# A change to a kernel

A Trainium2 kernel in raw Bass for eight cores. Each change is traced through the code before it is run; then its result is given, and at the end why.

## The inputs

The reference program's inputs, by name, type and shape, before any split over the cores:

~~~text
L0_attn_x: float32 [16, 2048, 1024]
L0_attn_conv_w: float32 [1024, 7]
L0_attn_norm1_w: float32 [1024]
L0_attn_norm2_w: float32 [1024]
L0_attn_Wdecay: float32 [1024, 1024]
L0_attn_bdecay: float32 [1024]
L0_attn_Wgate: float32 [1024, 1024]
L0_attn_bgate: float32 [1024]
L0_attn_state_scale: float32 []
L0_attn_Wk: float32 [1024, 256]
L0_attn_M: float32 [256, 256]
L0_attn_Wmem: float32 [256, 1024]
L0_attn_mem_scale: float32 []
L0_attn_Wc: float32 [3072, 1024]
L0_attn_bc: float32 [1024]
L0_attn_Wup: float32 [1024, 4096]
L0_attn_Wg: float32 [1024, 4096]
L0_attn_Wdown: float32 [4096, 1024]
L0_ffn_gate_W: float32 [1024, 8]
L0_ffn_W1: float32 [8, 1024, 512]
L0_ffn_b1: float32 [8, 512]
L0_ffn_W2: float32 [8, 512, 1024]
L0_ffn_b2: float32 [8, 1024]
L0_ffn_Ws1: float32 [1024, 512]
L0_ffn_bs1: float32 [512]
L0_ffn_Ws2: float32 [512, 1024]
L0_ffn_bs2: float32 [1024]
L0_ffn_route_scale: float32 []
~~~

## The kernel

This version passes the check below. Parts that the changes do not touch are left out, as marked.

~~~python
import numpy as np
from collections import Counter
from contextlib import ExitStack
import concourse.bass as bass
import concourse.mybir as mybir
from concourse.bass_utils import run_bass_kernel_spmd
F32 = mybir.dt.float32
BF16 = mybir.dt.bfloat16
I32 = mybir.dt.int32
AF = mybir.ActivationFunctionType
ALU = mybir.AluOpType
AX = mybir.AxisListType
P = 128
T = 2048
NSEQ = 2
D = 1024
DC = D // P
FT = 512
NF = T // FT
NTILE = T // P
TPF = FT // P
DM = 256
DF = 4096
E = 8
H = 512
HP = 8
NT = NSEQ * NTILE
NB = NSEQ * NF
# ... lines 29 to 31 left out
KB = 1024
TJ = NTILE * 2 + 7
NJ = NSEQ * TJ
TJ4 = (TJ + 3) // 4 * 4
SB0 = 16512
ROUTE_AT = 4
ROUTE_STEPS = 15
RANK_AT = ROUTE_AT + 3
TOK_AT = ROUTE_AT + ROUTE_STEPS
# ... lines 41 to 46 stand in the diff
class Waits:
# ... lines 48 to 50 left out
    def wait_ge(self, sem, value):
        if value > self.seen.get(sem.name, 0):
            self.eng.wait_ge(sem, value)
            self.seen[sem.name] = value
# ... lines 55 to 57 left out
        self.sem = sem
        self.n = 0
    def step(self, inst):
        self.n += 1
        inst.then_inc(self.sem, 1)
    def sync(self):
        if self.n:
            self.w.wait_ge(self.sem, self.n)
class Region:
    def __init__(self, nc, base):
        self.nc = nc
        self.at = base
    def take(self, name, shape, dt=F32):
        size = 2 if dt == BF16 else 4
        n = size * int(np.prod(shape[1:]))
        t = self.nc.alloc_sbuf_tensor_at(name, list(shape), dt, offset=self.at)
        self.at += (n + 31) // 32 * 32
        assert self.at <= 229344, (name, self.at)
        return t
def build():
    nc = bass.Bass("TRN2", target_bir_lowering=False)
    def din(name, shape, dt=F32):
        return nc.dram_tensor(name, list(shape), dt, kind="ExternalInput").ap()
    x_in = din("x", [NSEQ, T, D])
    y_out = nc.dram_tensor("y", [NSEQ, T, D], F32, kind="ExternalOutput").ap()
# ... lines 83 to 95 left out
    def scratch(name, shape, dt):
        return nc.dram_tensor(name, shape, dt, kind="Internal").ap()
    scr_w = scratch("scr_w", [NCH, P, 4096], BF16)
    scr_h2T = scratch("scr_h2T", [NB, P, DC, FT], BF16)
    scr_mix = scratch("scr_mix", [NSEQ, T, D], F32)
    scr_x1 = scratch("scr_x1", [NSEQ, T, D], F32)
# ... lines 102 to 108 stand in the diff
    tri_i = const("tri_i", np.triu(np.ones((P, P)), 1))
    pcol_i = const("pcol_i", np.arange(P).reshape(P, 1))
# ... lines 111 to 117 stand in the diff
        def sem(name):
            return es.enter_context(nc.semaphore(name))
        keep = Region(nc, SB0)
        eye_f = keep.take("eye_f", [P, P])
# ... lines 122 to 125 left out
        consts = keep.take("consts", [P, 8])
        n1w = keep.take("n1w", [P, DC]); n2w = keep.take("n2w", [P, DC])
        bd_c = keep.take("bdcol", [P, DC]); bg_c = keep.take("bgcol", [P, DC])
        cw_c = keep.take("cwcol", [P, DC * 7])
# ... lines 130 to 135 stand in the diff
        mvz = keep.take("mvz", [P, TPF, 2]); rz = keep.take("rz", [P, TPF])
        mvx = keep.take("mvx", [P, TPF, 2]); rx = keep.take("rx", [P, TPF])
        ve = keep.take("ve", [P, 2, TPF]); neghalf = keep.take("neghalf", [P, TPF])
        at_gt = keep.at
# ... lines 140 to 151 stand in the diff
        G2 = [keep.take(f"G2_{s}", [P, NTILE, 1]) for s in range(NSEQ)]
        SL1 = [keep.take(f"SL1_{s}", [P, NTILE], I32) for s in range(NSEQ)]
        SL2 = [keep.take(f"SL2_{s}", [P, NTILE], I32) for s in range(NSEQ)]
        TE = [keep.take(f"TE{s}", [P, TJ4], I32) for s in range(NSEQ)]
# ... lines 156 to 163 left out
        ab.at = max(ab.at, top + 50 * KB)
        at_wc = ab.at
        Wc1V = ab.take("Wc1V", [P, DC, D], BF16); Wc2V = ab.take("Wc2V", [P, DC, D], BF16)
        at_y = ab.at
        YV = ab.take("YV", [P, 2, D], BF16)
        bcb = ab.take("bcb", [P, D])
# ... lines 170 to 176 left out
        kT = ab.take("kT", [P, 2, FT], BF16)
        locT = ab.take("locT", [P, DC, FT], BF16)
        stT = ab.take("stT", [P, DC, FT], BF16)
        at_h2 = ab.at
        h2 = ab.take("h2", [P, TPF, D], BF16)
        h2Tst = ab.take("h2Tst", [P, DC, FT], BF16)
# ... lines 183 to 185 left out
        xr = ab.take("xr", [P, 8, D])
# ... lines 187 to 211 left out
        rt = Region(nc, at_g)
        hsT = [rt.take(f"hsT{i}", [P, 4, FT], BF16) for i in range(4)]
        rt = Region(nc, at_s)
        xgT = [rt.take(f"xgT{i}", [P, DC, P], BF16) for i in range(2)]
        yev = [rt.take(f"yev{i}", [P, D]) for i in range(2)]
        Ws2V = rt.take("Ws2V", [P, 4, D], BF16)
        assert rt.at <= at_b
        rt = Region(nc, at_c)
# ... lines 220 to 224 left out
        x1b = rt.take("x1b", [P, D])
# ... lines 226 to 230 left out
        x1L = [Region(nc, at_c + 4 * KB * i).take(f"x1L_{i}", [P, D]) for i in range(5)]
        xsP = Region(nc, page_at[4]).take("xsP", [P, DC, FT], BF16)
        rt = Region(nc, at_c)
# ... lines 234 to 238 left out
        over = rt.take("over", [P, E, NTILE]); nt = rt.take("nt", [P, E, 1]); incl = rt.take("incl", [P, E, 1])
        past = rt.take("past", [P, TJ4, E]); tj = rt.take("tj", [P, TJ4])
        assert rt.at <= at_c + 8 * KB
        rt = Region(nc, at_c)
        onp = rt.take("onp", [P, 2 * NTILE, P], BF16)
# ... lines 244 to 251 stand in the diff
            return pp[b // 2][:, (b % 2) * FT:(b % 2 + 1) * FT]
        def bankb(b, half_):
            return bank(b).bitcast(BF16)[:, half_ * FT:(half_ + 1) * FT]
        pairs = (pp[2], pp[3])
        def half(ap, hh):
            return ap[:, hh * FT:(hh + 1) * FT]
        def rows(dram, G):
            return dram[G // NTILE, (G % NTILE) * P:(G % NTILE + 1) * P, :]
# ... lines 260 to 268 left out
        wz_in = [sem(f"wz_in{i}") for i in range(2)]
# ... lines 270 to 276 stand in the diff
        k_acc = sem("k_acc"); kT_ready = sem("kT_ready")
        XT_acc = sem("XT_acc"); XT_ready = sem("XT_ready"); Y_acc = sem("Y_acc"); Y_ready = sem("Y_ready")
        comb_acc = sem("comb_acc"); mixed_ready = sem("mixed_ready")
        sq_ready = sem("sq_ready"); r2_ready = sem("r2_ready"); h2_ready = sem("h2_ready")
        h2T_acc = sem("h2T_acc"); h2T_ready = sem("h2T_ready")
        mix_out = [sem(f"mix_out{i}") for i in range(4)]
        h2T_out = sem("h2T_out")
# ... lines 284 to 294 left out
        logit_acc = sem("logit_acc"); lg_ready = sem("lg_ready"); score_ready = sem("score_ready")
# ... lines 296 to 306 left out
        y_st = [sem(f"y_st{i}") for i in range(2)]
# ... lines 308 to 310 left out
        x1b_in = sem("x1b_in")
        out_ready = sem("out_ready"); out_ready_pool = sem("out_ready_pool")
        y_out_done = [sem(f"y_out_done{i}") for i in range(3)]; y_out_doneL = [sem(f"y_out_doneL{i}") for i in range(5)]
# ... lines 314 to 319 left out
        def x1_landed(w):
            for i in range(TPF):
                w.wait_ge(x1_out[i], 16 * NB)
# ... lines 323 to 335 stand in the diff
            if i < NTILE:
                return yb1[i % 3], yb2[i % 2], yb_in[i % 3], 32 * (i // 3 + 1)
            q = i - NTILE
            return yb1L[q % 5], yb2L[q % 5], ybL_in[q % 5], 32 * (q // 5 + 1)
        def sum_pair(i):
            return pp[3] if i < NTILE or i % 2 == 0 else pp[2]
        def sync_program(sp):
# ... lines 343 to 348 stand in the diff
                    w.wait_ge(gu_acc, 2 * FC * (b - 1))
                else:
                    w.wait_ge(conv_acc, 2 * NB)
                    w.wait_ge(k_acc, 2 * NB)
                if b == 1:
                    w.wait_ge(comb_acc, 2 * NT)
                sp.dma_start(out=h2Tin[b % 2][:], in_=scr_h2T[b]).then_inc(h2Tin_in[b % 2], 16)
            def load_chunk(n):
                if n < 4:
                    w.wait_ge(zz_acc, 2 * DC * NB)
                elif n < RING:
                    w.wait_ge(conv_acc, 2 * NB)
# ... lines 361 to 364 left out
                sp.dma_start(out=ring[n % RING][:], in_=scr_w[n % NCH]).then_inc(ring_in[n % RING], 16)
            for dst, src in ((eye_f[:], eye_i), (cw_c[:], cw_i)):
                sp.dma_start(out=dst, in_=src).then_inc(eye_in, 16)
            for tt in range(TPF):
                load_x(tt)
            for dst, src in ((n1w[:], n1w_i), (n2w[:], n2w_i), (bd_c[:], bd_i), (bg_c[:], bg_i), (sscol[:], ss_i),
# ... lines 371 to 376 stand in the diff
                if F == NB - 1:
# ... lines 378 to 380 left out
                for G in range(F * TPF, (F + 1) * TPF):
                    w.wait_ge(mixed_ready, 2 * (G + 1))
                    sp.dma_start(out=rows(scr_mix, G), in_=xr[:, G % 8]).then_inc(mix_out[G % 4], 16)
                if F + 2 < NB:
                    for G in range(F * TPF, (F + 1) * TPF):
# ... lines 386 to 393 stand in the diff
            def load_xs(b, dst):
                w.wait_ge(xnT_out, 16 * (b + 1))
                sp.dma_start(out=dst, in_=scr_xnT[b]).then_inc(xs_in[b % NF], 16)
            def store_xnT(b):
# ... lines 398 to 400 left out
                sp.dma_start(out=scr_xnT[b], in_=xnT[:]).then_inc(xnT_out, 16)
            for b in range(NB):
                if b > 0:
                    load_h2T(b)
# ... lines 405 to 410 stand in the diff
                        load_page(r // 6)
                    if b == NB - 1:
                        if r == 4:
                            w.wait_ge(tok_ready, 1)
                            sp.dma_start(out=Ws1V[:], in_=scr_e[16].rearrange("p (c n) -> p c n", c=DC)).then_inc(ws1_in, 16)
# ... lines 416 to 432 left out
            w.wait_ge(xn_ready, NT - 2)
# ... lines 434 to 436 left out
            w.wait_ge(x1_ready, NT)
            load_page(15)
            x1_landed(w)
# ... lines 440 to 462 stand in the diff
                if i in (NTILE, NTILE + TPF):
# ... lines 464 to 473 stand in the diff
            w = Waits(pool)
# ... lines 475 to 481 left out
            pool.dma_start(out=WmV[:], in_=kcn(Wmem)).then_inc(wmem_in, 16)
            pool.dma_start(out=M_b[:], in_=kcn(M_i)).then_inc(wmem_in, 16)
# ... lines 484 to 509 left out
            def block_rstd(F):
# ... lines 511 to 516 left out
                pool.tensor_tensor(R1c[:, s], ve[:, 1], neghalf[:], ALU.pow).then_inc(rstd_ready, 1)
            block_rstd(0)
            halo(0)
            for F in range(NB):
                if F:
                    w.wait_ge(halo_ready, F + 1)
                    for r in range((F - 1) * 5, min(F * 5, NCH)):
# ... lines 524 to 533 stand in the diff
                    own.step(pool.tensor_scalar_add(SQc[:, G:G + 1], SQc[:, G:G + 1], D * 1e-6))
# ... lines 535 to 537 left out
            def cast_page(i):
# ... lines 539 to 541 left out
                elif i < 16:
                    hc, hh = (i - 8) // 2, (i - 8) % 2
# ... lines 544 to 580 left out
            for b in range(NB + 1):
# ... lines 582 to 586 left out
                for tt in range(TPF):
# ... lines 588 to 590 left out
                    else:
                        w.wait_ge(h2_ready, NT)
                        for i in range(4):
                            w.wait_ge(mix_out[i], 16 * NB)
                    pool.dma_start(out=zb[:, tt], in_=rows(scr_mix, G)).then_inc(mix_in[tt], 16)
                    if tt < 2:
                        pool.dma_start(out=xb[:, tt], in_=rows(x_in, G)).then_inc(xres_in[tt], 16)
                if 1 <= b <= 5:
                    for i in range(18 * (b - 1) // 5, 18 * b // 5):
                        cast_page(i)
# ... lines 601 to 626 stand in the diff
                own.step(pool.tensor_scalar_add(ro[:, sl], mvo[:, sl, 1:2], 1e-5))
                own.sync()
                own.step(pool.tensor_tensor(ro[:, sl], ro[:, sl], neghalf[:, 0:1], ALU.pow))
# ... lines 630 to 643 stand in the diff
                w.wait_ge(normed_ready, i + 1)
                x1_in(w, q)
                pool.tensor_tensor(y1[:], y1[:], x1L[q % 5][:], ALU.add).then_inc(out_ready_pool, 1)
# ... lines 647 to 672 stand in the diff
                for ci in range(2):
                    for tt in range(TPF):
                        c = 2 * p + ci
                        i = pe.transpose(bankb(b0, ci)[:, tt * P:(tt + 1) * P], src[:, tt, c * P:(c + 1) * P],
                                         eye_b[:])
                return i
            def turn_x(F):
                w.wait_ge(hn_ready, TPF * (F + 1))
                for p in range(4):
                    b0 = (2, 3, 0, 1)[p]
# ... lines 683 to 703 left out
            def convolve(F, g):
                w.wait_ge(halo_ready, F + 1)
                w.wait_ge(dve_setup, N_SETUP)
                if g:
                    w.wait_ge(loc_ready, F * DC + 4)
                elif F > 0:
                    w.wait_ge(mixed_ready, 2 * TPF * F)
                for s in range(7):
                    for ci in range(4):
                        c = 4 * g + ci
                        for r in range(4):
                            rs = slice(32 * r, 32 * r + 32)
                            i = pe.matmul(bank(4 + r)[32 * ci:32 * ci + 32, :], diags[rs, c * 7 + 6 - s],
# ... lines 717 to 722 stand in the diff
                w.wait_ge(kT_ready, 2)
# ... lines 724 to 743 left out
            for F in range(NB):
                w.wait_ge(hT_ready, DC * (F + 1))
                for u, (kind, c) in enumerate(UNITS):
                    pair_emptied(F, u - 2)
                    b0 = 2 * (u % 2)
# ... lines 749 to 758 left out
                    elif kind == "k":
                        if F == 0:
                            w.wait_ge(wk_in, 16)
                        for j in range(2):
                            for kc in range(DC):
                                i = pe.matmul(bank(b0 + j), WkV[:, kc, j * P:(j + 1) * P], hT[:, kc, HP:HP + FT],
                                              start=(kc == 0), stop=(kc == DC - 1))
                            i.then_inc(k_acc, 1)
                    elif F:
                        turn_h2(F - 1, c, (b0, b0 + 1))
# ... lines 769 to 796 stand in the diff
                for p in range(4):
                    turn_rows(xnr, 4 + p, p).then_inc(xnT_acc, 1)
            def logits(b):
# ... lines 800 to 809 left out
                i.then_inc(logit_acc, 1)
            def rank(s, b0):
                w.wait_ge(picks_ready, s + 1)
                w.wait_ge(route_in, 64)
                for k, tab in enumerate((tri, ones_p)):
                    i = pe.matmul(bank(b0)[:, k * P:(k + 1) * P], tab[:], picks[:].rearrange("p e t -> p (e t)"),
                                  start=True, stop=True)
                i.then_inc(rank_acc, 1)
# ... lines 818 to 825 stand in the diff
            for b in range(NB):
# ... lines 827 to 830 left out
                for fc in range(FC):
# ... lines 832 to 834 left out
                    if b == NF + 2 and fc == 1:
                        w.wait_ge(tok_ready, 1)
                    for kind in range(2):
# ... lines 838 to 840 left out
                        for kc in range(DC):
# ... lines 842 to 848 stand in the diff
                    if b > 0 and fc == 22:
                        turn_xn(b - 1)
                    if b > 0 and fc == 31:
                        logits(b - 1)
                if b == 0:
                    w.wait_ge(h2T_ready, DC * NB)
# ... lines 855 to 1004 left out
        def vector_program(v):
# ... lines 1006 to 1024 left out
            def row_stats(G):
                tt = G % TPF
                w.wait_ge(x_land[G % 8], 16 * (G // 8 + 1))
                for hh in range(2):
                    own.step(v.bn_stats(bns[:, tt, hh], half(xr[:, G % 8], hh)))
                own.sync()
                if tt == 0 and G:
                    w.wait_ge(rstd_ready, G // TPF)
                i = v.bn_aggr(mv[:, tt], bns[:, tt])
                if tt < TPF - 1:
                    own.step(i)
                else:
                    i.then_inc(var_ready, 1)
            def block_stats(F):
                s = slice(F * TPF, (F + 1) * TPF)
                w.wait_ge(rstd_ready, F + 1)
                own.step(v.tensor_scalar_mul(S1c[:, s], S1c[:, s], float((1 + 1e-6) ** -0.5)))
                own.step(v.scalar_tensor_tensor(NMRc[:, s], mv[:, :, 0], -1.0, R1c[:, s], ALU.mult, ALU.mult))
                own.sync()
                v.scalar_tensor_tensor(NMSc[:, s], mv[:, :, 0], -1.0, S1c[:, s],
                                       ALU.mult, ALU.mult).then_inc(stats_ready, 1)
# ... lines 1046 to 1067 left out
            v.tensor_scalar_mul(n2w[:], n2w[:], float(np.sqrt(D))).then_inc(dve_setup, 1)
            for F in range(NB):
# ... lines 1070 to 1073 left out
                    own.sync()
# ... lines 1075 to 1094 stand in the diff
                own.sync()
# ... lines 1096 to 1129 left out
            def spread(a, b_):
                return bass.broadcast_tensor_aps(a, b_)
# ... lines 1132 to 1149 left out
            def route(s, step):
# ... lines 1151 to 1172 left out
                elif step == 4:
                    w.wait_ge(rank_acc, s + 1)
                    v.tensor_copy(rk[:].rearrange("p k n -> p (k n)"),
                                  bank(0 if s == 0 else 7)[:, 0:2 * P]).then_inc(rank_copied, 1)
                    w.wait_ge(rank_copied, s + 1)
# ... lines 1178 to 1184 stand in the diff
                    own.step(v.reduce_sum(nt[:, :, 0], over[:], axis=AX.X))
# ... lines 1186 to 1197 left out
                elif step == 6:
                    slot_of(0, SL1[s], oh1)
                    slot_of(1, SL2[s], oh2)
                    v.tensor_copy(TE[s][:], tj[:]).then_inc(slots_ready, 1)
# ... lines 1202 to 1205 left out
                elif step == 8:
                    own.step(v.reduce_sum(til[:, :, 0], ge[:], axis=AX.X))
                    own.sync()
# ... lines 1209 to 1222 stand in the diff
                    if step < ROUTE_STEPS - 1:
                        own.step(i)
                    else:
                        i.then_inc(ones_ready, 1)
# ... lines 1227 to 1237 stand in the diff
                    w.wait_ge(silu_ready, N + 1)
                    w.wait_ge(gu_acc, 2 * N + 2)
                    v.tensor_mul(gT[:, fc, :], slu[fc % 2][:], bank(2 * (fc % 2) + 1)).then_inc(ff_ready, 1)
# ... lines 1241 to 1295 left out
            for n in range(NJ):
# ... lines 1297 to 1302 left out
                if n == 0:
                    for c in range(4, DC):
                        w.wait_ge(xnT_acc, 4 * (NB - 1) + c // 2 + 1)
                        w.wait_ge(xnT_out, 16 * (NB - 1))
# ... lines 1307 to 1312 left out
                    summed((n - SUM_AT) // 2 - 1, 2)
# ... lines 1314 to 1320 stand in the diff
            w = Waits(s)
            own = Chain(w, act_own)
            n = Counter()
            def normed(F):
                for tt in range(TPF):
                    G = F * TPF + tt
                    w.wait_ge(stats_ready, F + 1)
                    if F > 0:
                        w.wait_ge(xT_acc, 4 * F)
                    s.activation(hn[:, tt], xr[:, G % 8], AF.Identity, bias=NMSc[:, G:G + 1],
                                 scale=S1c[:, G:G + 1]).then_inc(hn_ready, 1)
            def take_x(F):
                for c in range(DC):
                    w.wait_ge(xT_acc, 4 * F + c // 2 + 1)
                    w.wait_ge(halo_ready, F + 1)
                    if F > 0:
                        w.wait_ge(scan_ready, DC * F)
                    s.activation(hT[:, c, HP:], bankb((2, 3, 0, 1)[c // 2], c % 2), AF.Identity,
                                 scale=n1w[:, c:c + 1]).then_inc(hT_ready, 1)
# ... lines 1340 to 1353 left out
            def normed2(G):
                for hh in range(2):
                    w.wait_ge(mixed_ready, 2 * G + hh + 1)
                F, tt = G // TPF, G % TPF
                if F > 0:
                    w.wait_ge(h2T_acc, 4 * F)
                elif tt == 0:
                    w.wait_ge(Y_acc, 4)
                s.activation(h2[:, tt], xr[:, G % 8], AF.Square, accum_out=SQc[:, G:G + 1]).then_inc(sq_ready, 1)
                w.wait_ge(r2_ready, G + 1)
                s.activation(h2[:, tt], xr[:, G % 8], AF.Identity, scale=R2c[:, G:G + 1]).then_inc(h2_ready, 1)
# ... lines 1365 to 1369 left out
            for F in range(NB):
                for u, (kind, c) in enumerate(UNITS):
                    b0 = 2 * (u % 2)
                    if kind == "zz":
# ... lines 1374 to 1377 left out
                        w.wait_ge(zz_acc, 2 * N + 1)
# ... lines 1379 to 1394 stand in the diff
                            s.copy(kT[:, j], bank(b0 + j)).then_inc(kT_ready, 1)
                    elif F:
                        take_h2(F - 1, c, (b0, b0 + 1))
                scaled_state(F, 6)
                if F == 0:
                    for p in range(4):
                        w.wait_ge(XT_acc, p + 1)
                        s.copy(XT[:, 2 * p:2 * p + 2, :].rearrange("p a b -> p (a b)"),
                               bank((2, 3, 0, 1)[p])).then_inc(XT_ready, 1)
                    for p in range(4):
                        w.wait_ge(Y_acc, p + 1)
                        s.activation(half(YV[:, p // 2], p % 2), bank(4 + p), AF.Identity,
                                     scale=mscol[:]).then_inc(Y_ready, 1)
# ... lines 1408 to 1417 stand in the diff
                if b:
                    w.wait_ge(xnT_out, 16 * b)
                s.copy(xnT[:, c], bankb(4 + c // 2, c % 2)).then_inc(xnT_ready, 1)
            def scores(q):
                w.wait_ge(lg_ready, NF * (q + 1))
                if q:
                    w.wait_ge(tok_ready, 1)
                    w.wait_ge(sh1_acc, 4 * NF)
                s.activation(sc[:], lg[:], AF.Sigmoid).then_inc(score_ready, 1)
            for b in range(NB):
                for fc in range(FC):
                    N = b * FC + fc
                    w.wait_ge(gu_acc, 2 * N + 1)
# ... lines 1431 to 1437 stand in the diff
                        take_xn(b - 1, fc - 22)
                if b == NF:
                    scores(0)
            def take_shared(b, hcs=range(4)):
                for hc in hcs:
                    w.wait_ge(sh1_acc, 4 * b + hc + 1)
                    s.activation(hsT[b % NF][:, hc, :], bank(2 + hc % 2), AF.Gelu,
                                 bias=bs1c[:, hc:hc + 1]).then_inc(hs_ready, 1)
# ... lines 1446 to 1530 left out
        return np.ascontiguousarray(a, dtype=f32)
# ... lines 1532 to 1572 left out
~~~

## The check

Each version is built for the chip and then run in the instruction-level simulator with its race detector on. The run must end, and the outputs must be finite and agree with the reference within bounds. A version can fail by a data race, a semaphore race, a deadlock, NaN or inf, wrong values, a read of memory that it has not written, or a refusal by the build. The simulator fills memory that was never written with NaN and refuses most reads of bytes that still belong to an earlier tile.

## Change 1, to the kernel above

~~~diff
--- before.py
+++ after.py
@@ -41,6 +41,8 @@
 SUM_AT = TJ + 5
 UNITS = [("zz", 0), ("zz", 1), ("zz", 2), ("k", 0), ("zz", 3), ("zz", 4), ("h2", 0), ("zz", 5), ("h2", 1),
          ("zz", 6), ("zz", 7)]
+MIX = [(0, 0, 16), (1, 0, 10), (0, 16, 18), (1, 10, 18), (2, 0, 18), (3, 0, 18)]
+LOC_AT = {2: (0, 0), 3: (0, 2), 5: (1, 0), 6: (1, 2)}
 NXG = 4
 IN_TURN = [(tt, step) for tt in range(TPF) for step in range(5)]
 SKEWED = sorted(IN_TURN, key=lambda p: (2 * p[0] + p[1], p[0]))
@@ -102,7 +104,7 @@
     scr_xn = [scratch(f"scr_xn{s}", [T, D], BF16) for s in range(NSEQ)]
     scr_xnT = scratch("scr_xnT", [NB, P, DC, FT], BF16)
     scr_e = scratch("scr_e", [18, P, 4096], BF16)
-    scr_y = [scratch(f"scr_y{s}", [TJ * P, D], F32) for s in range(NSEQ)]
+    scr_y = [scratch(f"scr_y{s}", [2 * T + TJ * P, D], F32) for s in range(NSEQ)]
     def const(name, a):
         return nc.inline_tensor(np.ascontiguousarray(a, dtype=np.float32), name).ap()
     eye_i = const("eye_i", np.eye(P))
@@ -111,7 +113,7 @@
     prow_i = const("prow_i", np.tile(np.arange(P) - P, (P, 1)))
     wrev_i = const("wrev_i", np.tile(np.arange(E, 0, -1), (P, 1)))
     mask_i = const("mask_i", np.tile(np.arange(E * NTILE) % NTILE > 0, (P, 1)))
-    full_i = const("full_i", np.tile(np.arange(NTILE) * P, (P, 1)))
+    full_i = const("full_i", np.tile(np.arange(2 * NTILE) * P, (P, 1)))
     jrow_i = const("jrow_i", np.tile(np.arange(TJ4), (P, 1)))
     es = ExitStack()
     with es:
@@ -130,6 +132,7 @@
         sscol = keep.take("sscol", [P, 1]); mscol = keep.take("mscol", [P, 1]); rscol = keep.take("rscol", [P, 1])
         bns = keep.take("bns", [P, TPF, 2, 6]); mv = keep.take("mv", [P, TPF, 2])
         carA = keep.take("carA", [P, DC]); carC = keep.take("carC", [P, DC])
+        at_st = keep.at
         S1c = keep.take("S1c", [P, NT]); R1c = keep.take("R1c", [P, NT])
         NMSc = keep.take("NMSc", [P, NT]); NMRc = keep.take("NMRc", [P, NT])
         SQc = keep.take("SQc", [P, NT]); R2c = keep.take("R2c", [P, NT])
@@ -140,12 +143,15 @@
         tri = keep.take("tri", [P, P], BF16); ones_p = keep.take("ones_p", [P, P], BF16)
         gateW_b = keep.take("gateW_b", [P, DC, E], BF16)
         wrev = keep.take("wrev", [P, 1, E]); mask = keep.take("mask", [P, E * NTILE])
-        full = keep.take("full", [P, 1, NTILE]); jrow = keep.take("jrow", [P, TJ4, 1])
+        full = keep.take("full", [P, 1, 2 * NTILE]); jrow = keep.take("jrow", [P, TJ4, 1])
         pcol = keep.take("pcol", [P, 1]); prow = keep.take("prow", [P, 1, P], BF16)
         lg = keep.take("lg", [P, NTILE, E])
         GT = Region(nc, at_gt).take("GT", [E + 1, 8 * P], BF16)
         assert at_gt + 2 * KB <= keep.at
         TOK = [keep.take(f"TOK{s}", [P, TJ], I32) for s in range(NSEQ)]
+        rt = Region(nc, at_st)
+        DST = [rt.take(f"DST{s}", [P, TJ], I32) for s in range(NSEQ)]
+        assert rt.at <= at_st + 4 * 4 * NT
         bs1c = keep.take("bs1c", [P, 4]); b2s = keep.take("b2s", [E + 1, D], BF16)
         b1z = keep.take("b1z", [P, H], BF16)
         G1 = [keep.take(f"G1_{s}", [P, NTILE, 1]) for s in range(NSEQ)]
@@ -244,8 +250,8 @@
         slf = rt.take("slf", [P, 2, NTILE, 1])
         til = rt.take("til", [P, 2 * NTILE, 1]); rem = rt.take("rem", [P, 2 * NTILE, 1])
         ge = rt.take("ge", [P, 2 * NTILE, TJ4], BF16)
-        ont = rt.take("ont", [P, 2, NTILE, 2, TJ], BF16)
-        tokf = rt.take("tokf", [P, TJ])
+        ont = rt.take("ont", [P, 2 * NTILE, 3, TJ], BF16)
+        dest = rt.take("dest", [P, TJ]); spare = rt.take("spare", [P, TJ]); held = rt.take("held", [P, TJ])
         assert rt.at <= at_hg
         pp = [es.enter_context(nc.psum_tensor(f"pp{i}", [P, 1024], F32)) for i in range(4)]
         def bank(b):
@@ -270,7 +276,7 @@
         wk_in = sem("wk_in"); wmem_in = sem("wmem_in"); wc_in = sem("wc_in")
         x_land = [sem(f"x_land{i}") for i in range(8)]
         var_ready = sem("var_ready"); rstd_ready = sem("rstd_ready")
-        scaled_ready = sem("scaled_ready"); res_ready = sem("res_ready"); stats_ready = sem("stats_ready"); hn_ready = sem("hn_ready"); halo_ready = sem("halo_ready")
+        stats_ready = sem("stats_ready"); hn_ready = sem("hn_ready"); halo_ready = sem("halo_ready")
         xT_acc = sem("xT_acc"); hT_ready = sem("hT_ready")
         zz_acc = sem("zz_acc"); sig_ready = sem("sig_ready"); scan_ready = sem("scan_ready")
         st_ready = sem("st_ready"); conv_acc = sem("conv_acc"); loc_ready = sem("loc_ready")
@@ -323,13 +329,11 @@
         def xnrows_landed(w, b):
             for i in range(TPF):
                 w.wait_ge(xnrow_out[i], 16 * b)
+        def by_dve(i):
+            return i < NTILE or i % 4 == 3
         def added(w, i):
-            if i < NTILE:
-                w.wait_ge(out_ready, i + 1)
-            elif i % 2:
-                w.wait_ge(out_ready, NTILE + (i - NTILE) // 2 + 1)
-            else:
-                w.wait_ge(out_ready_pool, (i - NTILE) // 2 + 1)
+            n = sum(by_dve(k) == by_dve(i) for k in range(i + 1))
+            w.wait_ge(out_ready if by_dve(i) else out_ready_pool, n)
         def x1_in(w, q):
             w.wait_ge(x_land[q % 5], 16 * (NT // 8 + q // 5 + 1))
         def sum_bufs(i):
@@ -343,6 +347,9 @@
             w = Waits(sp)
             def load_x(G):
                 sp.dma_start(out=xr[:, G % 8], in_=rows(x_in, G)).then_inc(x_land[G % 8], 16)
+            def store_h2T(F):
+                w.wait_ge(h2T_ready, DC * (F + 1))
+                sp.dma_start(out=scr_h2T[F], in_=h2Tst[:]).then_inc(h2T_out, 16)
             def load_h2T(b):
                 w.wait_ge(h2T_out, 16 * (b + 1))
                 if b >= 2:
@@ -371,6 +378,7 @@
                              (mscol[:], ms_i), (rscol[:], rs_i), (bcb[:], bc_i), (wrev[:, 0], wrev_i),
                              (mask[:], mask_i), (full[:, 0], full_i), (jrow[:, :, 0], jrow_i), (pcol[:], pcol_i), (bs1c[:], bs1_i)):
                 sp.dma_start(out=dst, in_=src).then_inc(consts_in, 16)
+            w.wait_ge(wc_in, 16)
             for tt in range(TPF):
                 load_x(TPF + tt)
             for F in range(NB):
@@ -386,8 +394,8 @@
                         w.wait_ge(mix_out[G % 4], 16 * (G // 4 + 1))
                         w.wait_ge(h2_ready, G + 1)
                         load_x(G + 8)
-                w.wait_ge(h2T_ready, DC * (F + 1))
-                sp.dma_start(out=scr_h2T[F], in_=h2Tst[:]).then_inc(h2T_out, 16)
+                if F < NB - 1:
+                    store_h2T(F)
             def load_page(i):
                 w.wait_ge(cast_e, 16 * 18)
                 sp.dma_start(out=page[i][:], in_=scr_e[i]).then_inc(w1_in if i < 8 else w2_in, 16)
@@ -405,6 +413,8 @@
                 for n in range(max(b * NCH, RING), (b + 1) * NCH):
                     r = n % NCH
                     load_chunk(n)
+                    if b == 0 and r == 8:
+                        store_h2T(NB - 1)
                     if b > 0 and r == 18:
                         store_xnT(b - 1)
                     if b == NB - 2 and r % 6 == 0:
@@ -440,23 +450,57 @@
             w.wait_ge(xn_ready, NT)
             load_page(14)
             store_xnT(NB - 1)
-            for n in range(NJ):
-                if n == RANK_AT:
-                    w.wait_ge(logit_acc, NB)
-                    w.wait_ge(xnT_out, 16 * NB)
-                    sp.dma_start(out=Ws2V[:], in_=scr_e[17].rearrange("p (c n) -> p c n", c=4)).then_inc(ws2_in, 16)
-                w.wait_ge(y_copied, 2 * (n + 1))
-                sp.dma_start(out=scr_y[n // TJ][(n % TJ) * P:(n % TJ + 1) * P, :], in_=yev[n % 2][:]).then_inc(y_st[n % 2], 16)
+            w.wait_ge(h_acc, RANK_AT)
+            w.wait_ge(logit_acc, NB)
+            w.wait_ge(xnT_out, 16 * NB)
+            sp.dma_start(out=Ws2V[:], in_=scr_e[17].rearrange("p (c n) -> p c n", c=4)).then_inc(ws2_in, 16)
+            def load_sum(i):
+                s, t = i // NTILE, i % NTILE
+                y1, y2, landed, _ = sum_bufs(i)
+                last = (s + 1) * TJ
+                for k in range(2):
+                    w.wait_ge(y_st[k], 16 * ((last + 1 - k) // 2))
+                if s == 0:
+                    w.wait_ge(tok_ready, 2)
+                    if i >= 3:
+                        w.wait_ge(y_out_done[i % 3], 16 * (i // 3))
+                    if i >= 2:
+                        w.wait_ge(sum2_ready, i - 1)
+                else:
+                    w.wait_ge(h_acc, NJ)
+                    if t >= 5:
+                        w.wait_ge(y_out_doneL[t % 5], 16 * (t // 5))
+                for k, y in enumerate((y1, y2)):
+                    sp.dma_start(out=y[:], in_=scr_y[s][k * T + t * P:k * T + (t + 1) * P, :]).then_inc(landed, 16)
+            def load_x1(i):
+                if i < NTILE:
+                    if i:
+                        added(w, i - 1)
+                    sp.dma_start(out=x1b[:], in_=rows(scr_x1, i)).then_inc(x1b_in, 16)
+                else:
+                    q = i - NTILE
+                    if q >= 5:
+                        added(w, i - 5)
+                    sp.dma_start(out=x1L[q % 5][:], in_=rows(scr_x1, i)).then_inc(x_land[q % 5], 16)
+            def store_out(i):
+                added(w, i)
+                done = y_out_done[i % 3] if i < NTILE else y_out_doneL[(i - NTILE) % 5]
+                sp.dma_start(out=rows(y_out, i), in_=sum_bufs(i)[0][:]).then_inc(done, 16)
+            load_sum(0)
+            load_sum(1)
+            load_x1(0)
+            for i in range(NTILE):
+                if i + 2 < NTILE:
+                    load_sum(i + 2)
+                store_out(i)
+                if i + 1 < NTILE:
+                    load_x1(i + 1)
             w.wait_ge(h_acc, NJ)
             load_xs(5, xsL[1][:])
-            def load_x1(i):
-                q = i - NTILE
-                if q >= 5:
-                    added(w, i - 5)
-                sp.dma_start(out=x1L[q % 5][:], in_=rows(scr_x1, i)).then_inc(x_land[q % 5], 16)
             for i in range(3):
                 w.wait_ge(y_out_done[i], 16 * ((NTILE + 2 - i) // 3))
-            w.wait_ge(sum2_ready, NTILE)
+            for i in range(NTILE, NTILE + 5):
+                load_sum(i)
             for i in range(NTILE, NTILE + 5):
                 load_x1(i)
             for i in range(NTILE, NT):
@@ -464,10 +508,11 @@
                     b = i // TPF + 2
                     w.wait_ge(sh1_acc, 4 * (b - 1))
                     load_xs(b, xsL[b % 2][:])
-                added(w, i)
-                sp.dma_start(out=rows(y_out, i), in_=sum_bufs(i)[0][:]).then_inc(y_out_doneL[(i - NTILE) % 5], 16)
+                store_out(i)
                 if i + 5 < NT:
                     load_x1(i + 5)
+                if i > NTILE and i + 4 < NT:
+                    load_sum(i + 4)
             for i in range(5):
                 w.wait_ge(y_out_doneL[i], 16 * ((NTILE + 4 - i) // 5))
         def gpsimd_program(pool):
@@ -524,10 +569,6 @@
                         cast_chunk(r)
                 if F + 1 < NB:
                     block_rstd(F + 1)
-                for G in range(F * TPF, (F + 1) * TPF):
-                    w.wait_ge(scaled_ready, G + 1)
-                    pool.tensor_tensor(xr[:, G % 8], xr[:, G % 8], bcb[:], ALU.add).then_inc(res_ready, 1)
-                if F + 1 < NB:
                     halo(F + 1)
                 for G in range(F * TPF, (F + 1) * TPF):
                     w.wait_ge(sq_ready, G + 1)
@@ -601,26 +642,12 @@
                 if b == NB - 1:
                     for n in range(NXG):
                         gather_x(n)
-            def load_sum(i):
-                s, t = i // NTILE, i % NTILE
-                y1, y2, landed, _ = sum_bufs(i)
-                last = (s + 1) * TJ
-                for k in range(2):
-                    w.wait_ge(y_st[k], 16 * ((last + 1 - k) // 2))
-                if s == 0:
-                    w.wait_ge(tok_ready, 2)
-                    if i >= 3:
-                        w.wait_ge(y_out_done[i % 3], 16 * (i // 3))
-                    if i >= 2:
-                        w.wait_ge(sum2_ready, i - 1)
-                else:
-                    w.wait_ge(h_acc, NJ)
-                    if t >= 5:
-                        w.wait_ge(y_out_doneL[t % 5], 16 * (t // 5))
-                for y, SL in ((y1, SL1), (y2, SL2)):
-                    pool.indirect_dma_start(out=y[:], out_offset=None, in_=scr_y[s],
-                                            in_offset=bass.IndirectOffsetOnAxis(ap=SL[s][:, t:t + 1], axis=0)
-                                            ).then_inc(landed, 16)
+            def scatter_y(n):
+                s = n // TJ
+                w.wait_ge(y_copied, 2 * (n + 1))
+                pool.indirect_dma_start(
+                    out=scr_y[s], out_offset=bass.IndirectOffsetOnAxis(ap=DST[s][:, n % TJ:n % TJ + 1], axis=0),
+                    in_=yev[n % 2][:], in_offset=None).then_inc(y_st[n % 2], 16)
             def sum_scale(i):
                 sl = i % 2
                 w.wait_ge(varo_ready, i + 1)
@@ -630,14 +657,6 @@
                 own.step(pool.tensor_scalar_mul(nmo[:, sl], mvo[:, sl, 0:1], -1.0))
                 own.sync()
                 pool.tensor_tensor(nmo[:, sl], nmo[:, sl], ro[:, sl], ALU.mult).then_inc(ro_ready, 1)
-            def load_x1(i):
-                x1_landed(w)
-                if i:
-                    w.wait_ge(out_ready, i)
-                pool.dma_start(out=x1b[:], in_=rows(scr_x1, i)).then_inc(x1b_in, 16)
-            def store_out(i):
-                added(w, i)
-                pool.dma_start(out=rows(y_out, i), in_=sum_bufs(i)[0][:]).then_inc(y_out_done[i % 3], 16)
             def add_x1(i):
                 q = i - NTILE
                 y1 = sum_bufs(i)[0]
@@ -647,26 +666,17 @@
             for n in range(NJ):
                 if n + NXG < NJ:
                     gather_x(n + NXG)
+                if n >= 2:
+                    scatter_y(n - 2)
                 i, odd = (n - SUM_AT) // 2, (n - SUM_AT) % 2
-                if -1 <= i < NTILE - 1 and not odd:
-                    load_sum(i + 1)
-                if 0 <= i <= NTILE and odd:
-                    if i < NTILE:
-                        sum_scale(i)
-                    if i >= 1:
-                        store_out(i - 1)
-                    if i < NTILE:
-                        load_x1(i)
-            for i in range(NTILE, NTILE + 4):
-                load_sum(i)
+                if 0 <= i < NTILE and odd:
+                    sum_scale(i)
+            scatter_y(NJ - 2)
+            scatter_y(NJ - 1)
             for i in range(NTILE, NT):
                 sum_scale(i)
-                if i > NTILE and i + 3 < NT:
-                    load_sum(i + 3)
-                if i % 2:
+                if i > NTILE and not by_dve(i - 1):
                     add_x1(i - 1)
-            for i in range(3):
-                w.wait_ge(y_out_done[i], 16 * ((NTILE + 2 - i) // 3))
         def tensor_program(pe):
             w = Waits(pe)
             def turn_rows(src, b0, p):
@@ -717,6 +727,26 @@
                                           hT[rs, c, HP - s:HP + FT - s], start=(s == 0), stop=(s == 6),
                                           tile_position=(32 * r, 32 * ci))
                 i.then_inc(conv_acc, 1)
+            def mix(F, tt, k0, k1):
+                G = F * TPF + tt
+                pt = pairs[tt % 2]
+                if tt == 0:
+                    w.wait_ge(loc_ready, DC * (F + 1))
+                    w.wait_ge(kT_ready, 2 * (F + 1))
+                elif G >= 2 and k0 == 0:
+                    w.wait_ge(mixed_ready, 2 * (G - 1))
+                for kc in range(k0, k1):
+                    if kc < 8:
+                        lhs, rhs = locT[:, kc, tt * P:(tt + 1) * P], Wc1V[:, kc]
+                    elif kc < 10:
+                        lhs, rhs = kT[:, kc - 8, tt * P:(tt + 1) * P], YV[:, kc - 8]
+                    else:
+                        w.wait_ge(st_ready, F * DC + kc - 9)
+                        lhs, rhs = stT[:, kc - 10, tt * P:(tt + 1) * P], Wc2V[:, kc - 10]
+                    for hh in range(2):
+                        i = pe.matmul(half(pt, hh), lhs, half(rhs, hh), start=(kc == 0), stop=(kc == 17))
+                        if kc == 17:
+                            i.then_inc(comb_acc, 1)
             def fold_memory():
                 w.wait_ge(wmem_in, 48)
                 w.wait_ge(sig_ready, 2 * DC)
@@ -769,28 +799,10 @@
                 if F == 0:
                     fold_memory()
                     w.wait_ge(wc_in, 32)
-                for tt in range(TPF):
-                    G = F * TPF + tt
-                    pt = pairs[tt % 2]
-                    if tt == 0:
-                        w.wait_ge(loc_ready, DC * (F + 1))
-                        w.wait_ge(kT_ready, 2 * (F + 1))
-                    elif G >= 2:
-                        w.wait_ge(mixed_ready, 2 * (G - 1))
-                    for kc in range(18):
-                        if kc < 8:
-                            lhs, rhs = locT[:, kc, tt * P:(tt + 1) * P], Wc1V[:, kc]
-                        elif kc < 10:
-                            lhs, rhs = kT[:, kc - 8, tt * P:(tt + 1) * P], YV[:, kc - 8]
-                        else:
-                            w.wait_ge(st_ready, F * DC + kc - 9)
-                            lhs, rhs = stT[:, kc - 10, tt * P:(tt + 1) * P], Wc2V[:, kc - 10]
-                        for hh in range(2):
-                            i = pe.matmul(half(pt, hh), lhs, half(rhs, hh), start=(kc == 0), stop=(kc == 17))
-                            if kc == 17:
-                                i.then_inc(comb_acc, 1)
-                    if tt == 1 and F + 1 < NB:
+                for tt, k0, k1 in MIX:
+                    if tt == 3 and F + 1 < NB:
                         turn_x(F + 1)
+                    mix(F, tt, k0, k1)
             def turn_xn(b):
                 w.wait_ge(xn_ready, TPF * (b + 1))
                 w.wait_ge(z_added, 8 * (b + 1))
@@ -818,8 +830,7 @@
             def fill_slots(s, b0):
                 w.wait_ge(ones_ready, s + 1)
                 for kt in range(2 * NTILE):
-                    i = pe.matmul(bank(b0)[:, 0:2 * TJ], onp[:, kt],
-                                  ont[:, kt // NTILE, kt % NTILE].rearrange("p a j -> p (a j)"),
+                    i = pe.matmul(bank(b0)[:, 0:3 * TJ], onp[:, kt], ont[:, kt].rearrange("p a j -> p (a j)"),
                                   start=(kt == 0), stop=(kt == 2 * NTILE - 1))
                 i.then_inc(tok_acc, 1)
             w.wait_ge(h2T_ready, DC * (NB - 1))
@@ -842,7 +853,7 @@
                             i = pe.matmul(bank(2 * (fc % 2) + kind), wv[:, kc, (fc % 4) * P:(fc % 4 + 1) * P],
                                           src[:, kc, :], start=(kc == 0), stop=(kc == DC - 1))
                         i.then_inc(gu_acc, 1)
-                    if b == 0 and fc == 3:
+                    if b == 0 and fc == 5:
                         w.wait_ge(mixed_ready, 2 * NT)
                         turn_h2(NB - 1, 0, (4, 5))
                         turn_h2(NB - 1, 1, (6, 7))
@@ -1075,20 +1086,22 @@
                 if F == 0:
                     w.wait_ge(dve_setup, N_SETUP)
                 for c in range(DC):
-                    if c in (0, 4) and F + 1 < NB:
-                        for tt in range(c // 2, c // 2 + 2):
-                            row_stats((F + 1) * TPF + tt)
                     decay(F, c)
-                    if c == 5 and F + 1 < NB:
-                        block_stats(F + 1)
-                own.sync()
+                if F + 1 < NB:
+                    for tt in range(TPF):
+                        row_stats((F + 1) * TPF + tt)
                 for tt in range(TPF):
                     G = F * TPF + tt
+                    w.wait_ge(hn_ready, G + 1)
+                    own.step(v.scalar_tensor_tensor(xr[:, G % 8], xr[:, G % 8], R1c[:, G:G + 1], bcb[:],
+                                                    ALU.mult, ALU.add))
+                    if tt == 0 and F + 1 < NB:
+                        block_stats(F + 1)
+                    own.sync()
                     for hh in range(2):
                         w.wait_ge(comb_acc, 2 * G + hh + 1)
-                        w.wait_ge(res_ready, G + 1)
-                        v.tensor_add(half(xr[:, G % 8], hh), half(pairs[tt % 2], hh),
-                                     half(xr[:, G % 8], hh)).then_inc(mixed_ready, 1)
+                        v.scalar_tensor_tensor(half(xr[:, G % 8], hh), half(pairs[tt % 2], hh), NMRc[:, G:G + 1],
+                                               half(xr[:, G % 8], hh), ALU.add, ALU.add).then_inc(mixed_ready, 1)
             def finish(b, tt, step):
                 G = b * TPF + tt
                 seq, g = G // NTILE, G % NTILE
@@ -1178,7 +1191,7 @@
                     own.step(v.tensor_tensor_scan(cum[:].rearrange("p e t -> p (e t)"), mask[:], rk[:, 1], 0.0,
                                                   ALU.mult, ALU.add))
                     own.sync()
-                    own.step(v.tensor_tensor(over[:], *spread(cum[:, :, NTILE - 1:NTILE], full[:]), ALU.is_gt))
+                    own.step(v.tensor_tensor(over[:], *spread(cum[:, :, NTILE - 1:NTILE], full[:, :, 0:NTILE]), ALU.is_gt))
                     own.step(v.tensor_tensor(base[:].rearrange("p e t -> p (e t)"),
                                              cum[:].rearrange("p e t -> p (e t)"), rk[:, 1], ALU.subtract))
                     own.sync()
@@ -1209,14 +1222,12 @@
                     own.step(v.scalar_tensor_tensor(rem[:, :, 0], til[:, :, 0], -float(P),
                                                     slf[:].rearrange("p k t o -> p (k t o)"), ALU.mult, ALU.add))
                 elif step == 9:
-                    own.step(v.tensor_tensor(ont[:, :, :, 0].rearrange("p k t j -> p (k t) j"),
-                                             ge[:, :, 0:TJ], ge[:, :, 1:TJ + 1], ALU.subtract))
-                    own.sync()
-                    own.step(v.tensor_scalar_mul(ont[:, :, :, 1], ont[:, :, :, 0], pcol[:]))
+                    own.step(v.tensor_tensor(ont[:, :, 2], ge[:, :, 0:TJ], ge[:, :, 1:TJ + 1], ALU.subtract))
+                    own.sync()
+                    own.step(v.tensor_scalar_mul(ont[:, :, 1], ont[:, :, 2], pcol[:]))
                 elif step == 10:
-                    for k in range(2):
-                        own.step(v.tensor_tensor(ont[:, k, :, 0], *spread(
-                            ont[:, k, :, 0], full[:].rearrange("p o t -> p t o")), ALU.mult))
+                    own.step(v.tensor_tensor(ont[:, :, 0], *spread(ont[:, :, 2], full[:].rearrange("p o t -> p t o")),
+                                             ALU.mult))
                 elif step < ROUTE_STEPS:
                     q = slice(8 * (step - 11), 8 * (step - 10))
                     i = v.tensor_tensor(onp[:, q], *spread(prow[:], rem[:, q]), ALU.is_equal)
@@ -1227,11 +1238,24 @@
                 else:
                     w.wait_ge(tok_acc, s + 1)
                     pt = bank(3 if s == 0 else 7)
-                    own.step(v.tensor_copy(tokf[:], pt[:, 0:TJ]))
-                    own.sync()
-                    own.step(v.tensor_tensor(tokf[:], tokf[:], pt[:, TJ:2 * TJ], ALU.add))
-                    own.sync()
-                    v.tensor_copy(TOK[s][:], tokf[:]).then_inc(tok_ready, 1)
+                    own.step(v.tensor_copy(dest[:], pt[:, 0:TJ]))
+                    own.step(v.tensor_scalar(spare[:], jrow[:, 0:TJ, 0], float(P), pcol[:], ALU.mult, ALU.add))
+                    own.sync()
+                    own.step(v.tensor_tensor(dest[:], dest[:], pt[:, TJ:2 * TJ], ALU.add))
+                    own.step(v.tensor_scalar_add(spare[:], spare[:], float(2 * T)))
+                    own.sync()
+                    own.step(v.tensor_scalar(held[:], dest[:], float(T), float(-T), ALU.is_ge, ALU.mult))
+                    own.step(v.tensor_copy(ge[:, 0, 0:TJ], pt[:, 2 * TJ:3 * TJ]))
+                    own.sync()
+                    own.step(v.tensor_tensor(held[:], held[:], dest[:], ALU.add))
+                    own.step(v.scalar_tensor_tensor(tj[:, 0:TJ], ge[:, 0, 0:TJ], -1.0, spare[:], ALU.mult, ALU.mult))
+                    own.sync()
+                    own.step(v.tensor_copy(TOK[s][:], held[:]))
+                    own.step(v.tensor_tensor(spare[:], spare[:], tj[:, 0:TJ], ALU.add))
+                    own.sync()
+                    own.step(v.tensor_tensor(dest[:], dest[:], spare[:], ALU.add))
+                    own.sync()
+                    v.tensor_copy(DST[s][:], dest[:]).then_inc(tok_ready, 1)
             for b in range(NB):
                 for fc in range(FC):
                     N = b * FC + fc
@@ -1314,7 +1338,7 @@
             for i in range(NTILE, NT):
                 summed(i, 0)
                 summed(i, 1)
-                if i > NTILE and i % 2 == 0:
+                if i > NTILE and by_dve(i - 1):
                     summed(i - 1, 2)
             summed(NT - 1, 2)
         def scalar_program(s):
@@ -1379,16 +1403,13 @@
                         s.activation(dk[z][:, 1:], bank(b0), AF.Sigmoid, bias=bd_c[:, c:c + 1]).then_inc(sig_ready, 1)
                         w.wait_ge(zz_acc, 2 * N + 2)
                         s.activation(gt[z][:], bank(b0 + 1), AF.Sigmoid, bias=bg_c[:, c:c + 1]).then_inc(sig_ready, 1)
-                        if c % 4 >= 2:
-                            w.wait_ge(conv_acc, 2 * F + c // 4 + 1)
-                            for r in (2 * (c % 4) - 4, 2 * (c % 4) - 3):
-                                s.copy(locT[:, 4 * (c // 4) + r], bank(4 + r)).then_inc(loc_ready, 1)
+                        if c in LOC_AT:
+                            q, r0 = LOC_AT[c]
+                            w.wait_ge(conv_acc, 2 * F + q + 1)
+                            for r in (r0, r0 + 1):
+                                s.copy(locT[:, 4 * q + r], bank(4 + r)).then_inc(loc_ready, 1)
                         if c >= 2:
                             scaled_state(F, c - 2)
-                        if c in (4, 5):
-                            for G in range(F * TPF + 2 * c - 8, F * TPF + 2 * c - 6):
-                                s.activation(xr[:, G % 8], xr[:, G % 8], AF.Identity, bias=NMRc[:, G:G + 1],
-                                             scale=R1c[:, G:G + 1]).then_inc(scaled_ready, 1)
                     elif kind == "k":
                         for j in range(2):
                             w.wait_ge(k_acc, 2 * F + j + 1)
@@ -1408,10 +1429,9 @@
                 scaled_state(F, 7)
                 if F + 1 < NB:
                     normed(F + 1)
-                normed2(F * TPF)
-                if F + 1 < NB:
-                    take_x(F + 1)
-                for tt in range(1, TPF):
+                for tt in range(TPF):
+                    if tt == 2 and F + 1 < NB:
+                        take_x(F + 1)
                     normed2(F * TPF + tt)
             def take_xn(b, c):
                 w.wait_ge(xnT_acc, 4 * b + c // 2 + 1)
@@ -1431,7 +1451,7 @@
                     if N >= 2:
                         w.wait_ge(ff_ready, N - 1)
                     s.activation(slu[fc % 2][:], bank(2 * (fc % 2)), AF.Silu).then_inc(silu_ready, 1)
-                    if b == 0 and fc == 3:
+                    if b == 0 and fc == 5:
                         take_h2(NB - 1, 0, (4, 5))
                         take_h2(NB - 1, 1, (6, 7))
                     if b and 22 <= fc < 30:
~~~

### Trace

1. Hunks in order.
- MIX and LOC_AT constants are added.
- `scr_y` grows to `2 * T + TJ * P` rows, and `full` to 32 columns.
- DST overlays S1c, R1c and NMSc at `at_st`.
- `ont` becomes [P, 32, 3, TJ], and `tokf` becomes `dest`, `spare` and `held`.
- `scaled_ready` and `res_ready` are dropped, and `added` counts by `by_dve`.
- SP gains `store_h2T`, a wait `wc_in` 16 before rows 4-7, `load_sum`, `load_x1` and `store_out`.
- Pool loses the residual add and those loads, and gains `scatter_y`.
- PE gains `mix`; `turn_x` now stands before tt=3; `fill_slots` writes 3*TJ columns; the last `turn_h2` moves to fc 5.
- DVE scales xr itself, takes `row_stats` after the decays and computes DST.
- ACT moves the loc copies and `take_x`.

2. MIX accumulation. tt 0 uses pp[2] (banks 4, 5) and tt 1 uses pp[3] (banks 6, 7). Can the interleaved groups clear each other's bits? The order is (0, 0-15), (1, 0-9), (0, 16-17), (1, 10-17). `start=(kc == 0)` falls once per bank, and the two open groups lie in different banks, so each `first_mm` clears only its own. The bank wait `mixed_ready, 2 * (G - 1)` is taken when k0 == 0: G=2 waits 2, G=31 waits 60. At F=1, tt=0, convolve has already waited `mixed_ready` 8. `turn_x` uses banks 0-3. Nothing collides.

3. Residual. Formerly xr*R1c + NMRc + bcb + pair. Now xr*R1c + bcb, then (pair + NMRc) + xr: the same sum. Each row waits `hn_ready, G + 1`, so ACT has read xr. `own.sync()` comes before the second instruction. NMRc was written by `block_stats` and synced there. bcb arrives in the same consts list as n2w, which DVE has already scaled. Only one input is in PSUM.

4. Does the new DVE order lock? In loop F: decays, `row_stats(F+1)`, scale of tt 0, `block_stats(F+1)`, which waits `rstd_ready` F+2. Pool's `block_rstd(F+1)` needs only `var_ready` from those rows, and precedes the `sq_ready` waits. ACT's `normed(F+1)` then supplies `hn_ready`, which PE's `turn_x(F+1)` wants before tt=3. Tiles 0 to 2 do not wait for it. ACT's `take_x` follows `normed2` of tt 0 and 1, whose `comb_acc` counts come before `turn_x` on PE. No cycle appears.

5. LOC_AT. c=2 and 3 take conv count 2F+1; c=5 and 6 take 2F+2. The second convolve needs `loc_ready` F*8+4, reached at c=3. Where PE issues that convolve is among left-out lines. ACT signals sig for c=5 before the conv wait, so the pair of zz 5 is already free. The printed lines show no cycle.

6. Last h2T store. It moves to `b == 0 and r == 8`, which occurs if RING <= 8; RING is left out. The store needs `h2T_ready` 64, from the turns now at fc 5. That step reads chunks of the second group of four fc, loaded earlier in the ring. Nothing printed breaks.

7. DST space: TJ = 39, 156 bytes rounded to 160, two make 320 of 512. The old statistics are last read in the F loop, long before `tok_acc`. `ont` grows by 2496 bytes and the three vectors by 320; `at_hg` is not printed, so the total cannot be formed.

8. DST values. `dest` is kt*128 + p, at most 4095. Each bf16 part is a multiple of 128 up to 31*128, or p, so it is exact. A held slot at 4095 gives token 4095 - 2048 = 2047. An empty slot has count 0 and gets 4096 + j*128 + p, at most 9087, inside 4096 + 4992 rows. `tj` lies in the bytes of `onp`; its write follows `tok_acc`, so PE has finished reading `onp`. All destinations are distinct, which the Trainium skill demands of a scatter.

9. Scatter order. `scatter_y(0)` runs at n=2 after `gather_x` has used TOK, whose signal `tok_ready` now follows DST. That wait is in left-out lines. `y_st[0]` must reach 320 and `y_st[1]` 304 for sequence 0: 20 even and 19 odd scatters, correct. Scatters on the two semaphores overlap in time, but their rows are disjoint.

10. Sums on SP. `load_sum(2)` needs `sum2_ready` 1; `load_sum(3)` follows `store_out(0)` and needs `y_out_done[0]` 16. In the tail, `load_sum(21)` stands after `store_out(17)`, and `load_x1(21)` after `store_out(16)`. The removed `sum2_ready` wait is covered by six, five and five stores in `y_out_done`, each after `added`. `by_dve` gives DVE 19, 23, 27, 31 on both sides, so the counts agree.

11. The added `w.wait_ge(wc_in, 16)`. Who raises wc_in? PE waits `w.wait_ge(wc_in, 32)` before using Wc1V and Wc2V, so two increments of 16 reach it. The issuing lines are left out. Can SP's 16 be met by either? The Trainium skill's DMA page says a semaphore counts up to 16 engines that finish independently, and that two DMAs in flight on one semaphore can pass a wait with neither complete. It also says that completion is not FIFO on a queue. No printed wait puts one weight load after the other, and SP does not wait for 32.

12. Is the wait harmless to data? The rows it delays do not read the weights, so no value depends on it. As a semaphore wait, however, it asks for an intermediate count that either load can supply. Elsewhere the printed code waits for full counts (`route_in, 64`) or rotates one semaphore per slot (`x_land`, `mix_out`, `y_st`). This is the one printed wait for half of a shared count.

13. Weighing. The arithmetic, buffers and counts of the large moves close. The scatters are a small remaining risk. The earliest fault on the printed lines is the half-count wait on `wc_in`, met by different increments, near the start of SP's program. If the left-out lines put the two loads in order, the version would likely pass. The forecast is a semaphore race.

Verdict before the run: it fails with a semaphore race (chance of passing: 40 in 100).

### Result

The version failed with a semaphore race.

~~~text
SemaphoreRace: SP (I-256) waits for semaphore $112 wc_in >= 16, which can be met by Pool (I-1103) (incremented it to 16) and also by Pool (I-1104) (incremented it to 32): on hardware the wait may pass after either.
~~~

## Trying a fix

Steps 11 to 13 found it: SP's added `w.wait_ge(wc_in, 16)` can pass on Pool's I-1103 or I-1104. The repair asks for both increments, 32, as PE already does. The wait before rows 4-7 stays in its place.

~~~diff
--- before.py
+++ after.py
@@ -379,5 +379,5 @@
                              (mask[:], mask_i), (full[:, 0], full_i), (jrow[:, :, 0], jrow_i), (pcol[:], pcol_i), (bs1c[:], bs1_i)):
                 sp.dma_start(out=dst, in_=src).then_inc(consts_in, 16)
-            w.wait_ge(wc_in, 16)
+            w.wait_ge(wc_in, 32)
             for tt in range(TPF):
                 load_x(TPF + tt)
~~~

At 32 both Pool loads must have finished, so neither can meet the wait alone, and PE's wait shows that 32 is reached. The new risk is a deadlock if the second load needs rows 4-7; the adjacent numbers I-1103 and I-1104 make that unlikely. The larger risk is a later fault that this early stop hid, in the scatters, the moved store or the `ont` space. A pass is the likelier outcome. Chance of passing: 77 in 100.

The patched version passed the check.

The run confirms that a wait for both increments closes the race and that the program ends, with no other fault that the check reports; the patched version was not run on a chip. The patch cures the fault. It gives up starting rows 4-7 at half the count, before both weight loads have landed. In the forecast, "PE's wait shows that 32 is reached" is too strong: PE waits later, and only the run shows that 32 comes without rows 4-7.

## Why change 1 failed

The deciding rule is in the Trainium skill's DMA page: each engine adds its share when its own data has landed, so with two DMAs in flight on one semaphore a partial total names neither. Before the change, the printed lines waited on `wc_in` only in PE, for the full total.

Would a chip be harmed? By that page the early pass can happen there, but the wait holds back only SP's own later transfers, first `load_x(TPF + tt)`, which writes rows 4 to 7 of `xr` and reads no weight. PE waits for 32 before it uses Wc1V and Wc2V. On the printed lines an early pass would change only timing; not run on a chip.

The trace in hindsight. The forecast was right. Step 11 decided it, with step 12 adding that this is a half-count. Step 11 rested on left-out lines for the issuing of the two loads, and inferred them from PE's `wc_in, 32`; the message confirms two Pool increments and settles the doubt whether something ordered them.

Step 12 is false in "This is the one printed wait for half of a shared count": `w.wait_ge(kT_ready, 2)` and `w.wait_ge(tok_ready, 1)` also take partial totals, as engine-ordered signals. `load_h2T` and `load_xs` take partial totals of `h2T_out` and `xnT_out` too, single DMA semaphores that stores raise. It is the one such wait printed on DMA loads that share a semaphore and are not shown to be ordered.

Steps 5, 6, 7 and 9 left points to unprinted lines; the patched version keeps all that code, and passed.

To carry over. When a change adds a wait on a DMA semaphore, count every transfer that increments it: a wait below the full total is sound only if every increment that it does not count is ordered after the wait, or after the increments that it counts.
